# A change to a kernel

A Trainium2 kernel in Tile for eight cores. Each change is traced through the code before it is run; then its result is given, and at the end why.

## The inputs

From the reference program:

~~~python
kernel_name = 'mk_macaron_d1_jaxref_r4_709d52'
~~~

The reference program's inputs, by name, type and shape, before any split over the cores:

~~~text
L0_attn_hidden_states: bfloat16 [1, 2048, 512]
L0_attn_Wq: bfloat16 [512, 768]
L0_attn_Wk: bfloat16 [512, 768]
L0_attn_Wv: bfloat16 [512, 768]
L0_attn_Wa: bfloat16 [512, 6]
L0_attn_Wb: bfloat16 [512, 6]
L0_attn_Wg: bfloat16 [512, 768]
L0_attn_Wo: bfloat16 [768, 512]
L0_attn_conv_q: bfloat16 [768, 4]
L0_attn_conv_k: bfloat16 [768, 4]
L0_attn_conv_v: bfloat16 [768, 4]
L0_attn_rms_w: bfloat16 [128]
L0_ffn_gate_w: bfloat16 [8, 512]
L0_ffn_gate_b: bfloat16 [8]
L0_ffn_bias: bfloat16 [8]
L0_ffn_w1: bfloat16 [8, 352, 512]
L0_ffn_b1: bfloat16 [8, 352]
L0_ffn_w2: bfloat16 [8, 512, 352]
L0_ffn_b2: bfloat16 [8, 512]
~~~

## The kernel

This version passes the check below. Parts that the changes do not touch are left out, as marked.

~~~python
import math
from contextlib import ExitStack
import ml_dtypes
import numpy as np
import concourse.bass as bass
from concourse import mybir
from concourse.libnrt import PhysicalAddress
from concourse.replica_groups import get_dma_mask_from_physical, logical_to_physical_core_id
FP32 = mybir.dt.float32
BF16 = mybir.dt.bfloat16
U32 = mybir.dt.uint32
ACT = mybir.ActivationFunctionType
# ... lines 13 to 15 left out
T = 256
D = 512
E = 8
H = 352
EH = E * H
NJ = EH // 128
MAGIC = 12582912.0
EPS = 1e-5
# ... lines 24 to 29 left out
def _consts():
    bf = ml_dtypes.bfloat16
    sel = np.zeros((128, 3, 2, 128), np.float32)
    for i in range(3):
        for h in range(2):
            cols = slice(64 * h, 64 * h + 64)
            sel[2 * i + h, i, 0, cols] = 1.0
            sel[32 + 2 * i + h, i, 0, cols] = 1.0
            sel[64 + 2 * i + h, i, 1, cols] = 1.0
    selE = np.zeros((8, 8, 128), np.float32)
    for e in range(E):
        selE[e, e] = 1.0
# ... lines 42 to 47 left out
    cf[:, 130] = EPS
# ... lines 49 to 62 left out
    return idb.astype(bf), sel.astype(bf), selE.astype(bf), cf, carry, halo.astype(bf)
def kernel(tc, ins, outs):
# ... lines 65 to 71 left out
    selE_d = nc.inline_tensor(selE_np, name="selE_tab")
# ... lines 73 to 75 left out
    with ExitStack() as es:
        cst = es.enter_context(tc.tile_pool(name="cst", bufs=1))
        wp = es.enter_context(tc.tile_pool(name="wp", bufs=1))
        act = es.enter_context(tc.tile_pool(name="act", bufs=1))
        wk = es.enter_context(tc.tile_pool(name="wk", bufs=2))
        ps = es.enter_context(tc.tile_pool(name="ps", bufs=4, space=bass.MemoryType.PSUM))
        pst = es.enter_context(tc.tile_pool(name="pst", bufs=2, space=bass.MemoryType.PSUM))
        psy = es.enter_context(tc.tile_pool(name="psy", bufs=1, space=bass.MemoryType.PSUM))
# ... lines 84 to 86 left out
        hbuf = cst.tile([24, D], BF16, name="hbuf")
        cbuf = cst.tile([9, 8, 128], FP32, name="cbuf")
        every = act.tile([128, 7, 2, D], BF16, name="every")
# ... lines 90 to 93 left out
        s_w2, s_halo, s_carry = cc.sems
        es.enter_context(tc.manual_schedule(engines={ENG.PE, ENG.Pool, ENG.DVE, ENG.Activation}))
        x0 = act.tile([128, 2, D], BF16, name="x0")
        xv = x_d[0].rearrange("(t p) d -> p t d", p=128)
        w1n = raww.tile([128, NJ, D], BF16, name="w1n")
        w1v = g("ffn_w1")[:, :, :].rearrange("e h d -> (e h) d").rearrange("(j p) d -> p j d", p=128)
        idt = cst.tile([128, 258], BF16, name="idt")
        ident = idt[:, 0:128]
        nident = idt[:, 128:256]
# ... lines 103 to 113 stand in the diff
        nc.scalar.dma_start(out=w1n[:, 0:2], in_=w1v[:, 0:2])
        nc.sync.dma_start(out=w1n[:, 2:6], in_=w1v[:, 2:6])
        nc.scalar.dma_start(out=w2o[:], in_=g("ffn_w2")[:, :, :].rearrange("e p h -> p e h"))
        nc.sync.dma_start(out=cf[:], in_=cf_d[:, :])
        nhalf = cst.tile([128, 1], FP32, name="nhalf")
# ... lines 119 to 131 stand in the diff
        hsel = cst.tile([24, 3], BF16, name="hsel")
        cmask = cst.tile([128, 9], FP32, name="cmask")
        sel = cst.tile([128, 3, 2, 128], BF16, name="sel")
        for i, n in enumerate(("q", "k", "v")):
            nc.sync.dma_start(
                out=cw[:, i], in_=g("attn_conv_" + n)[:, :].rearrange("(i p e) k -> p i e k", i=3, p=128)
            )
        for i, n in enumerate(("Wa", "Wb")):
            nc.sync.dma_start(out=wab[:, i], in_=g("attn_" + n)[:, :].rearrange("(k p) c -> p k c", p=128))
        for b in range(2):
            nc.sync.dma_start(out=rw[64 * b : 64 * b + 64], in_=g("attn_rms_w")[:].rearrange("(p e) -> p e", e=2))
        nc.sync.dma_start(out=sel[:], in_=sel_d[:, :, :, :])
        nc.sync.dma_start(out=idt[:, 128:258], in_=id_d[:, 128:258])
# ... lines 145 to 181 stand in the diff
        w2s = raww.tile([128, 11, 128], BF16, name="w2s")
        w2of = w2o[:].rearrange("p e h -> p (e h)")
        def prep_w2(lo, hi):
            p = pst.tile([128, 1024], BF16, tag="pt", name="pt")
            for j in range(lo, hi):
                nc.tensor.transpose(p[:, (j - lo) * 128 : (j - lo + 1) * 128], w2of[:, j * 128 : (j + 1) * 128], ident)
            nc.scalar.copy(w2s[:, lo:hi], p[:, 0 : 128 * (hi - lo)].rearrange("p (j d) -> p j d", d=128))
        w2v = w2T[:].rearrange("p (q h) j d -> p q h j d", h=2)
        gwT = cst.tile([128, 4, 8], BF16, name="gwT")
        b1T = cst.tile([128, NJ], FP32, name="b1T")
        def prep_small():
            p_ = pst.tile([128, 1024], BF16, tag="pt", name="pt")
            for k in range(4):
                nc.tensor.transpose(p_[:, k * 8 : k * 8 + 8], gw_n[:, k * 128 : (k + 1) * 128], ident[0:8, 0:8])
            nc.tensor.transpose(p_[:, 32:54], b1n[:], ident[0:22, 0:22])
            nc.vector.tensor_copy(out=b1T[:], in_=p_[:, 32:54])
            nc.vector.tensor_copy(out=gwT[:].rearrange("p k e -> p (k e)"), in_=p_[:, 0:32])
        class Gate:
            def scores(self, xnT):
                sc = ps.tile([128, 2, 8], FP32, tag="ps", name="sc")
# ... lines 202 to 215 stand in the diff
                    nc.vector.max(m8[:, t], s[:, t])
                dd = wk.tile([128, 2, 1], FP32, tag="dd", name="dd")
                nc.vector.tensor_sub(dd[:], m8[:, :, 0:1], m8[:, :, 1:2])
                self.th = wk.tile([128, 2, 1], FP32, tag="th", name="th")
                nc.scalar.activation(self.th[:], dd[:], ACT.Tanh, scale=0.5)
                for t in range(2):
                    nc.vector.max_index(i8[:, t], m8[:, t], s[:, t])
                self.i8 = i8
            def onehot(self):
                idf = wk.tile([128, 2, 2], FP32, tag="idf", name="idf")
                nc.vector.tensor_copy(out=idf[:], in_=self.i8[:, :, 0:2])
                self.eq = wk.tile([128, 2, 2, 8], FP32, tag="eq", name="eq")
                nc.vector.tensor_tensor(
                    out=self.eq[:],
                    in0=cf[:, 136:144].unsqueeze(1).unsqueeze(1).to_broadcast([128, 2, 2, 8]),
                    in1=idf[:].unsqueeze(3).to_broadcast([128, 2, 2, 8]),
                    op=ALU.is_equal,
                )
                self.gg = wk.tile([128, 2, 2], FP32, tag="gg", name="gg")
                for u, v in ((0, 0.25), (1, -0.25)):
                    nc.vector.tensor_scalar(
                        out=self.gg[:, :, u : u + 1], in0=self.th[:], scalar1=v, scalar2=0.25, op0=ALU.mult, op1=ALU.add
                    )
# ... lines 239 to 251 stand in the diff
                p = ps.tile([128, 2, T], FP32, tag="ps", name="pb")
                for u in range(2):
                    nc.tensor.matmul(p[:, u], lhsT=selE[:, e + u], rhs=self.combT[:], start=True, stop=True)
                if e % 4 == 0:
                    nc.scalar.copy(self.cbt[:, e : e + 2], p[:])
                else:
                    nc.vector.tensor_copy(out=self.cbt[:, e : e + 2], in_=p[:])
        def scale_h(h, cbt, j):
            e0 = j * 128 // H
            e1 = (j * 128 + 127) // H
            if e0 == e1:
                nc.vector.tensor_mul(h[:, j], h[:, j], cbt[:, e0])
                return
            b = e1 * H - j * 128
            if b == 32:
                nc.vector.tensor_mul(h[0:32, j], h[0:32, j], cbt[0:32, e0])
                nc.vector.tensor_mul(h[32:64, j], h[32:64, j], cbt[32:64, e1])
                nc.vector.tensor_mul(h[64:128, j], h[64:128, j], cbt[64:128, e1])
            elif b == 64:
                nc.vector.tensor_mul(h[0:64, j], h[0:64, j], cbt[0:64, e0])
                nc.vector.tensor_mul(h[64:128, j], h[64:128, j], cbt[64:128, e1])
            else:
                assert b == 96
                nc.vector.tensor_mul(h[0:64, j], h[0:64, j], cbt[0:64, e0])
                nc.vector.tensor_mul(h[64:96, j], h[64:96, j], cbt[64:96, e0])
                nc.vector.tensor_mul(h[96:128, j], h[96:128, j], cbt[96:128, e1])
        phs = {}
        def up_mm(j, xnT, s=slice(0, T)):
            if j not in phs:
                phs[j] = ps.tile([128, T], FP32, tag="ps", name="ph")
            for k in range(4):
                nc.tensor.matmul(
                    phs[j][:, s], lhsT=w1T[:, k, j * 128 : (j + 1) * 128], rhs=xnT[:, k, s], start=(k == 0), stop=(k == 3)
                )
        def up_act(j, h):
            nc.scalar.activation(h[:, j], phs.pop(j)[:], ACT.Silu, bias=b1T[:, j : j + 1])
        def down(t, h, y, lo, hi):
            for j in range(lo, hi):
                nc.tensor.matmul(
                    y[:],
                    lhsT=h[:, j, t * 128 : (t + 1) * 128],
                    rhs=w2v[:, :, j // 11, j % 11, :],
# ... lines 294 to 302 stand in the diff
            for _ in range(n):
                nc.tensor.matmul(p[:], lhsT=wz[:, 0:128], rhs=wz[:], start=True, stop=True)
        def send(oc, n, t, c):
            for arm in tc.SwitchCoreId([ENG.Pool], n=256):
                rank = arm.logical % 8
                peers = [logical_to_physical_core_id(arm.logical - rank + r, arm.node_id_4) for r in range(8)]
                masks = [get_dma_mask_from_physical(q, peers[0]) for q in peers]
                if rank == 0:
                    oc.wait_entry_barrier(synchronizes=[every[:, :, t, c]])
                    oc.wait_inc(oc.sems[n], sum(bin(m).count("1") for m in masks[1:]), acquire=[every[:, :, t, c]])
                    continue
                dst = PhysicalAddress.from_phys(peers[0], node_id=arm.node_id_4)
                oc.remote_dma(
                    every[:, rank - 1, t, c],
                    x3[:, t, c],
                    remote_sem=oc.sems[n],
                    pid=dst.pnc,
# ... lines 320 to 341 stand in the diff
        def ldw(nm):
            t = wp.tile([128, 4, 768], BF16, name=nm)
            nc.gpsimd.dma_start(out=t[:], in_=g("attn_" + nm)[:, :].rearrange("(k p) c -> p k c", p=128))
            return t
        wk_, wq, wv, wg = ldw("Wk"), ldw("Wq"), ldw("Wv"), ldw("Wg")
        wo = wp.tile([128, 3, 2, D], BF16, name="wo")
        nc.gpsimd.dma_start(out=wo[:], in_=g("attn_Wo")[:, :].rearrange("(i p e) n -> p i e n", i=3, p=128))
        nc.gpsimd.memset(every[:], 0.0)
# ... lines 350 to 386 stand in the diff
            in_=cwf[:].rearrange("p c k -> p (c k)").unsqueeze(2).to_broadcast([128, 48, 128]),
            pattern=[[0, 48], [-1, 128]],
            compare_op=ALU.is_equal,
            fill=0.0,
            base=0,
            channel_multiplier=1,
        )
        wabx = cst.tile([128, 4, 128], BF16, name="wabx")
        nc.gpsimd.memset(wabx[:], 0.0)
        nc.gpsimd.tensor_copy(out=wabx[:, :, 0:6], in_=wab[:, 0])
        nc.gpsimd.tensor_copy(out=wabx[:, :, 32:38], in_=wab[:, 0])
        nc.gpsimd.tensor_copy(out=wabx[:, :, 64:70], in_=wab[:, 1])
        zer = cst.tile([64, T], BF16, name="zer")
        nc.gpsimd.memset(zer[:], 0.0)
# ... lines 401 to 407 stand in the diff
        nc.gpsimd.memset(cd[:], 0.0)
        rwf = cst.tile([128, 2], FP32, name="rwf")
        nc.gpsimd.tensor_copy(out=rwf[:], in_=rw[:])
        wes.close()
# ... lines 412 to 424 stand in the diff
        cc.wait_inc(s_halo, inc, acquire=[hbuf[:]])
# ... lines 426 to 438 stand in the diff
            pv = p[:, 0 : 3 * n].rearrange("p (c n) -> p c n", c=3)
            for u in range(3):
                w, off = srcs[3 * grp + u]
                end = 256 * (off // 256 + 1)
                for k in range(4):
                    nc.tensor.matmul(pv[:, u], lhsT=w[:, k, off:end:2], rhs=xT[:, k, lo:hi], start=(k == 0), stop=(k == 3))
            dst = raw[:, 3 * grp : 3 * grp + 3, lo:hi]
            if eng == "act":
                nc.scalar.copy(dst, pv)
            else:
                nc.vector.tensor_copy(out=dst, in_=pv)
        sg = att.tile([128, 3, 2, T], BF16, name="sg")
        def gate(i, t):
            s = slice(128 * t, 128 * t + 128)
            p = ps.tile([128, 2, 128], FP32, tag="ps", name="pg")
# ... lines 454 to 461 left out
                    )
            nc.scalar.activation(sg[:, i, :, s], p[:], ACT.Silu)
        for grp in range(4):
            proj(grp, 131, 259, "act")
        p = ps.tile([128, 4, 4], FP32, tag="ps", name="phl")
        for k in range(4):
            nc.tensor.matmul(p[:, k, 0:3], lhsT=hbuf[:, k * 128 : (k + 1) * 128], rhs=hsel[:], start=True, stop=True)
        for i in range(3):
# ... lines 470 to 484 stand in the diff
        nc.vector.tensor_copy(out=abT[:], in_=al32[:])
        nc.vector.tensor_sub(abT[32:64], al32[32:64], abT[32:64])
        csb = att.tile([128, 3, 2, T], BF16, name="csb")
        alS = att.tile([128, 3, T], FP32, name="alS")
        be = att.tile([128, 3, T], BF16, name="be")
        pk = att.tile([128, 9], FP32, name="pk")
# ... lines 491 to 497 stand in the diff
                    )
            u = wk.tile([128, T], FP32, tag="u", bufs=3, name="u")
            nc.scalar.activation(u[:], p[:, 0:T], ACT.Copy, scale=cf[:, 128:129])
            us[i] = u
        def reduce_angle(i):
            u = us[i]
            kk = wk.tile([128, T], FP32, tag="kk", name="kk")
            nc.vector.tensor_scalar_add(kk[:], u[:], MAGIC)
            r = wk.tile([128, T], FP32, tag="r", bufs=3, name="r")
            nc.vector.scalar_tensor_tensor(
                out=r[:], in0=kk[:], scalar=MAGIC, in1=u[:], op0=ALU.subtract, op1=ALU.subtract
            )
            rs_[i] = r
        def trig(i):
            r = rs_[i]
            ra = wk.tile([128, T], FP32, tag="ra", name="ra")
# ... lines 514 to 540 stand in the diff
        vv = att.tile([128, 3, 2, T], BF16, name="vv")
        def vconv(i):
# ... lines 543 to 557 stand in the diff
        def write(i):
            p = ps.tile([128, 2, T], FP32, tag="ps", name="pw")
            nc.tensor.matmul(p[:, 0], lhsT=ident, rhs=mm[:, 0, i, 0], start=True, stop=False)
            nc.tensor.matmul(p[:, 0], lhsT=nident, rhs=mm[:, 1, i, 1], start=False, stop=True)
            nc.tensor.matmul(p[:, 1], lhsT=ident, rhs=mm[:, 0, i, 1], start=True, stop=False)
            nc.tensor.matmul(p[:, 1], lhsT=ident, rhs=mm[:, 1, i, 0], start=False, stop=True)
            return p
        def scan(i, p):
            for e in range(2):
# ... lines 567 to 607 stand in the diff
        inc = cc.remote_dma_broadcast_einops(cbuf[:], pkT[:], remote_sem=s_carry, repeat="R p f -> S p R f")
# ... lines 609 to 616 stand in the diff
        nc.vector.tensor_copy(
            out=ca[:, :, 1:9].rearrange("p (i e) r -> p i e r", e=2),
            in_=p[:, :, 6:9].rearrange("p r c -> p c r").unsqueeze(2).to_broadcast([128, 3, 2, 8]),
        )
        cr = att.tile([128, 6, 9], FP32, name="cr")
        nc.vector.tensor_tensor_scan(
            cr[:].rearrange("p c r -> p (c r)"),
            ca[:].rearrange("p c r -> p (c r)"),
            cd[:].rearrange("p c r -> p (c r)"),
            initial=0.0,
            op0=ALU.mult,
            op1=ALU.add,
        )
        nc.vector.tensor_mul(cr[:], cr[:], cmask[:].unsqueeze(1).to_broadcast([128, 6, 9]))
        carry = att.tile([128, 6], FP32, name="carry")
        nc.vector.reduce_sum(carry[:], cr[:], axis=mybir.AxisListType.X)
        cce.close()
        ot = att.tile([128, 3, 2, T], BF16, name="ot")
        sq = hh[:, 12 * T : 18 * T].rearrange("p (i e t) -> p i e t", i=3, e=2)
        og = att.tile([128, 3, 2, T], BF16, name="og")
        pss = ps.tile([128, 2, 6], FP32, tag="ps", name="pss")
        for i in range(3):
            for e in range(2):
                nc.vector.scalar_tensor_tensor(
                    out=ot[:, i, e],
                    in0=pal[i][:, 0:T],
                    scalar=carry[:, 2 * i + e : 2 * i + e + 1],
                    in1=loc[:, i, e],
                    op0=ALU.mult,
                    op1=ALU.add,
                )
            nc.scalar.activation(sq[:, i], ot[:, i], ACT.Square)
            for t in range(2):
                for e in range(2):
                    nc.tensor.matmul(
                        pss[:, t, 2 * i : 2 * i + 2],
                        lhsT=sq[:, i, e, t * 128 : (t + 1) * 128],
                        rhs=blk2,
# ... lines 655 to 674 stand in the diff
            s = slice(128 * t, 128 * t + 128)
            p = ps.tile([128, 3, 128], FP32, tag="ps", name="prb")
            for i in range(3):
                nc.tensor.matmul(p[:, i], lhsT=sel[:, i, 0], rhs=rr[:, s], start=True, stop=True)
            if t == 0:
                b = p
            else:
# ... lines 682 to 700 stand in the diff
        NF = 3
        for j in range(NF):
            up_mm(j, xnT, slice(0, 128))
        transpose_tile(xn[1], xnT[:, :, 128:256])
        for j in range(NF):
            up_mm(j, xnT, slice(128, 256))
# ... lines 707 to 712 stand in the diff
            if j == NF:
                gt.scores(xnT)
            if j == NF + 1:
                gt.pick()
            if j == NF + 2:
                gt.onehot()
                gt.weigh()
            if j == 9:
                gt.comb()
            if j in (10, 11, 12, 13):
                gt.bcast(2 * (j - 10))
            if j >= 13:
                while done < j:
                    scale_h(h, gt.cbt, done)
                    done += 1
                    if j < NJ - 1 and done % 4 == 0:
                        break
        while done < NJ:
            scale_h(h, gt.cbt, done)
            done += 1
# ... lines 733 to 748 stand in the diff
                nc.tensor.matmul(
                    y[:, c],
                    lhsT=h[:, j, 128:256],
                    rhs=w2v[:, 2 * n : 2 * n + 2, j // 11, j % 11, :],
                    start=False,
                    stop=(j == NJ - 1),
                )
            finish_part(1 + n, 1, c, y)
~~~

## The check

Each version is built for the chip and then run in the instruction-level simulator with its race detector on. The run must end, and the outputs must be finite and agree with the reference within bounds. A version can fail by a data race, a semaphore race, a deadlock, NaN or inf, wrong values, a read of memory that it has not written, or a refusal by the build. The simulator fills memory that was never written with NaN and refuses most reads of bytes that still belong to an earlier tile. Tile gives a tile its slot at its first write; tiles of one tag take their slots in the order in which the code first writes them, while other ready work may be reordered; a deadlock over slots is found when the kernel is built.

## Change 1, to the kernel above

~~~diff
--- before.py
+++ after.py
@@ -103,11 +103,16 @@
         blk2 = idt[:, 256:258]
         w2o = raww.tile([128, 4, H], BF16, name="w2o")
         gw_n = cst.tile([8, D], BF16, name="gw_n")
-        gb = cst.tile([1, 16], BF16, name="gb")
+        gb = cst.tile([128, 2, 8], BF16, name="gb")
         b1n = cst.tile([22, 128], BF16, name="b1n")
-        b2 = cst.tile([8, D], BF16, name="b2")
+        b2 = cst.tile([128, D], BF16, name="b2")
         cf = cst.tile([128, 144], FP32, name="cf")
-        selE = cst.tile([8, 8, 128], BF16, name="selE")
+        selE = cst.tile([128, 8, 128], BF16, name="selE")
+        cmz = cst.tile([128, 2, 128], BF16, name="cmz")
+        wz = cst.tile([128, 512], BF16, name="wz")
+        nc.vector.memset(wz[:], 1.0)
+        nc.vector.memset(cmz[:], 0.0)
+        nc.vector.memset(selE[:], 0.0)
         nc.sync.dma_start(out=x0[:, 0], in_=xv[:, 0])
         nc.scalar.dma_start(out=idt[:, 0:128], in_=id_d[:, 0:128])
         nc.sync.dma_start(out=x0[:, 1], in_=xv[:, 1])
@@ -119,13 +124,11 @@
         nc.gpsimd.memset(nhalf[:], -0.5)
         nc.gpsimd.dma_start(out=gw_n[:], in_=g("ffn_gate_w")[:, :])
         nc.gpsimd.dma_start(out=b1n[:], in_=g("ffn_b1")[:, :].flatten().rearrange("(j p) -> j p", p=128))
-        nc.gpsimd.dma_start(out=gb[:, 0:8], in_=g("ffn_gate_b")[:].rearrange("(o e) -> o e", o=1))
-        nc.gpsimd.dma_start(out=gb[:, 8:16], in_=g("ffn_bias")[:].rearrange("(o e) -> o e", o=1))
         nc.sync.dma_start(out=w1n[:, 6:11], in_=w1v[:, 6:11])
         nc.sync.dma_start(out=w1n[:, 11:16], in_=w1v[:, 11:16])
-        nc.sync.dma_start(out=selE[:], in_=selE_d[:, :, :])
+        nc.sync.dma_start(out=selE[0:8], in_=selE_d[:, :, :])
         nc.sync.dma_start(out=w1n[:, 16:22], in_=w1v[:, 16:22])
-        nc.sync.dma_start(out=b2[:], in_=g("ffn_b2")[:, :])
+        nc.sync.dma_start(out=b2[0:8], in_=g("ffn_b2")[:, :])
         wab = cst.tile([128, 2, 4, 6], BF16, name="wab")
         cw = cst.tile([128, 3, 3, 2, 4], BF16, name="cw")
         rw = cst.tile([128, 2], BF16, name="rw")
@@ -145,37 +148,40 @@
         pid = nc.sync.partition_id()
         nc.sync.dma_start(out=hsel[:], in_=halo_d[bass.ds(pid, 1), :, :].rearrange("o p k -> p (o k)"))
         nc.sync.dma_start(out=cmask[:], in_=carry_d[bass.ds(pid, 1), :, :].rearrange("o p k -> p (o k)"))
-        ones = cst.tile([1, 128], BF16, name="ones")
-        wz = cst.tile([128, 512], BF16, name="wz")
-        nc.vector.memset(wz[:], 1.0)
-        nc.vector.memset(ones[:], 1.0)
         dum = cst.tile([8, 4], BF16, name="dum")
-        nc.scalar.activation(dum[0:1, 0:1], ones[:, 0:1], ACT.Silu)
-        def layernorm(xin, xn):
-            st = wk.tile([128, 6], FP32, tag="st", name="st")
-            nc.vector.bn_stats(st[:], xin)
-            mv = wk.tile([128, 2], FP32, tag="mv", name="mv")
-            nc.vector.bn_aggr(mv[:], st[:])
-            ve = wk.tile([128, 1], FP32, tag="ve", name="ve")
-            nc.vector.tensor_scalar_add(ve[:], mv[:, 1:2], EPS)
-            rs = wk.tile([128, 1], FP32, tag="rs", name="rs")
-            nc.gpsimd.tensor_tensor(out=rs[:], in0=ve[:], in1=nhalf[:], op=ALU.pow)
-            nc.vector.tensor_scalar(
-                out=xn, in0=xin, scalar1=mv[:, 0:1], scalar2=rs[:, 0:1], op0=ALU.subtract, op1=ALU.mult
-            )
+        nc.scalar.activation(dum[:, 0:1], wz[0:8, 0:1], ACT.Silu)
+        class LN:
+            def __init__(self, xin):
+                self.xin = xin
+            def stats(self):
+                st = wk.tile([128, 6], FP32, tag="st", name="st")
+                nc.vector.bn_stats(st[:], self.xin)
+                self.mv = wk.tile([128, 2], FP32, tag="mv", name="mv")
+                nc.vector.bn_aggr(self.mv[:], st[:])
+                ve = wk.tile([128, 1], FP32, tag="ve", name="ve")
+                nc.vector.tensor_scalar_add(ve[:], self.mv[:, 1:2], EPS)
+                self.rs = wk.tile([128, 1], FP32, tag="rs", name="rs")
+                nc.gpsimd.tensor_tensor(out=self.rs[:], in0=ve[:], in1=nhalf[:], op=ALU.pow)
+            def apply(self, xn):
+                nc.vector.tensor_scalar(
+                    out=xn, in0=self.xin, scalar1=self.mv[:, 0:1], scalar2=self.rs[:, 0:1], op0=ALU.subtract, op1=ALU.mult
+                )
+        def split_hl(y, hi, lo):
+            nc.scalar.copy(hi, y)
+            nc.vector.tensor_sub(lo, y, hi)
         def transpose_tile(xn, dst):
             p = pst.tile([128, 1024], BF16, tag="pt", name="pt")
             for k in range(4):
                 nc.tensor.transpose(p[:, k * 128 : (k + 1) * 128], xn[:, k * 128 : (k + 1) * 128], ident)
             nc.vector.tensor_copy(out=dst, in_=p[:, 0:512].rearrange("p (k t) -> p k t", k=4))
         w1T = wp.tile([128, 4, EH], BF16, name="w1T")
-        def prep_w1(j):
+        def prep_w1(j, eng=None):
             p = pst.tile([128, 1024], BF16, tag="pt", name="pt")
             for k in range(4):
                 nc.tensor.transpose(p[:, k * 128 : (k + 1) * 128], w1n[:, j, k * 128 : (k + 1) * 128], ident)
             dst = w1T[:, :, j * 128 : (j + 1) * 128]
             src = p[:, 0:512].rearrange("p (k t) -> p k t", k=4)
-            if j % 3 == 2:
+            if (eng or ("act" if j % 3 == 2 else "dve")) == "act":
                 nc.scalar.copy(dst, src)
             else:
                 nc.vector.tensor_copy(out=dst, in_=src)
@@ -202,14 +208,12 @@
                 for t in range(2):
                     for k in range(4):
                         nc.tensor.matmul(
-                            sc[:, t], lhsT=xnT[:, k, t * 128 : (t + 1) * 128], rhs=gwT[:, k], start=(k == 0), stop=False
+                            sc[:, t], lhsT=xnT[:, k, t * 128 : (t + 1) * 128], rhs=gwT[:, k], start=(k == 0), stop=(k == 3)
                         )
-                    nc.tensor.matmul(sc[:, t], lhsT=ones[:], rhs=gb[:, 0:8], start=False, stop=False)
-                    nc.tensor.matmul(sc[:, t], lhsT=ones[:], rhs=gb[:, 8:16], start=False, stop=True)
                 self.sc = sc
             def pick(self):
                 s = wk.tile([128, 2, 8], FP32, tag="s", name="s")
-                nc.vector.tensor_copy(out=s[:], in_=self.sc[:])
+                nc.vector.tensor_add(s[:], self.sc[:], gsum[:].unsqueeze(1).to_broadcast([128, 2, 8]))
                 m8 = wk.tile([128, 2, 8], FP32, tag="m8", name="m8")
                 i8 = wk.tile([128, 2, 8], U32, tag="i8", name="i8")
                 for t in range(2):
@@ -239,13 +243,12 @@
             def weigh(self):
                 em = wk.tile([128, 2, 2, 8], FP32, tag="em", name="em")
                 nc.vector.tensor_mul(em[:], self.eq[:], self.gg[:].unsqueeze(3).to_broadcast([128, 2, 2, 8]))
-                self.cm = wk.tile([128, 2, 8], BF16, tag="cm", name="cm")
-                nc.vector.tensor_add(self.cm[:], em[:, :, 0], em[:, :, 1])
+                nc.vector.tensor_add(cmz[:, :, 0:8], em[:, :, 0], em[:, :, 1])
             def comb(self):
-                self.combT = wk.tile([8, T], BF16, tag="combT", name="combT")
-                p = ps.tile([8, 1024], BF16, tag="ps", name="pc")
+                self.combT = wk.tile([128, T], BF16, tag="combT", name="combT")
+                p = ps.tile([128, 1024], BF16, tag="ps", name="pc")
                 for t in range(2):
-                    nc.tensor.transpose(p[:, t * 128 : (t + 1) * 128], self.cm[:, t], ident)
+                    nc.tensor.transpose(p[:, t * 128 : (t + 1) * 128], cmz[:, t], ident)
                 nc.vector.tensor_copy(out=self.combT[:], in_=p[:, 0:256])
                 self.cbt = act.tile([128, E, T], BF16, tag="cbt", name="cbt")
             def bcast(self, e):
@@ -294,9 +297,11 @@
                     start=False,
                     stop=(j == NJ - 1),
                 )
-        def ytile(t, combT):
+        def ytile(t, combT, res):
             y = psy.tile([128, D], FP32, tag=f"y{t}", name=f"y{t}")
             nc.tensor.matmul(y[:], lhsT=combT[:, t * 128 : (t + 1) * 128], rhs=b2[:], start=True, stop=False)
+            for r in res:
+                nc.tensor.matmul(y[:], lhsT=ident, rhs=r, start=False, stop=False)
             return y
         def warm(n):
             p = pst.tile([128, 512], FP32, tag="pt", name="pwarm")
@@ -320,22 +325,32 @@
                     routing_id=dst.rid,
                     dma_engine_mask=masks[rank],
                 )
-        x1 = act.tile([128, 2, D], FP32, name="x1")
         xnT = act.tile([128, 4, T], BF16, tag="xnT", name="xnT")
         xn = [wk.tile([128, D], BF16, tag="xn", name="xn") for t in range(2)]
-        for t in range(2):
-            layernorm(x0[:, t], xn[t][:])
-        warm(9)
-        prep_w1(0)
-        prep_w1(1)
-        transpose_tile(xn[0], xnT[:, :, 0:128])
         h = act.tile([128, NJ, T], BF16, tag="h", name="h")
         gt = Gate()
         done = 0
+        ln = [LN(x0[:, t]) for t in range(2)]
+        ln[0].stats()
+        ln[1].stats()
+        nc.gpsimd.dma_start(out=gb[:, 0], in_=g("ffn_gate_b")[:].rearrange("(o e) -> o e", o=1).to_broadcast([128, 8]))
+        nc.gpsimd.dma_start(out=gb[:, 1], in_=g("ffn_bias")[:].rearrange("(o e) -> o e", o=1).to_broadcast([128, 8]))
+        nc.gpsimd.memset(b2[:], 0.0)
+        ln[0].apply(xn[0][:])
+        warm(8)
+        prep_w1(0, "act")
+        prep_w1(1, "act")
+        transpose_tile(xn[0], xnT[:, :, 0:128])
+        ln[1].apply(xn[1][:])
+        up_mm(0, xnT, slice(0, 128))
+        up_mm(1, xnT, slice(0, 128))
         transpose_tile(xn[1], xnT[:, :, 128:256])
-        up_mm(0, xnT)
+        prep_w1(2, "dve")
+        up_mm(0, xnT, slice(128, 256))
+        up_mm(1, xnT, slice(128, 256))
+        prep_w1(3, "dve")
+        up_mm(2, xnT)
         prep_w2(0, 6)
-        up_mm(1, xnT)
         prep_w2(6, 11)
         inc = cc.remote_dma_broadcast_einops(w2T[:], w2s[:], remote_sem=s_w2, repeat="R p j f -> S p R j f")
         cc.wait_inc(s_w2, inc, acquire=[w2T[:]])
@@ -350,37 +365,39 @@
         prep_small()
         up_act(0, h)
         up_act(1, h)
-        prep_w1(2)
-        prep_w1(3)
-        gt.scores(xnT)
-        for j in range(2, NJ):
+        gsum = cst.tile([128, 8], FP32, name="gsum")
+        nc.vector.tensor_add(gsum[:], gb[:, 0], gb[:, 1])
+        up_act(2, h)
+        prep_w1(4)
+        for j in range(3, NJ):
             if j + 2 < NJ:
                 prep_w1(j + 2)
             up_mm(j, xnT)
             up_act(j, h)
-            if j == 2:
+            if j == 3:
+                gt.scores(xnT)
                 gt.pick()
-            if j == 3:
+            if j == 4:
                 gt.onehot()
-            if j == 4:
+            if j == 5:
                 gt.weigh()
-            if j == 6:
+            if j == 7:
                 gt.comb()
-            if j in (7, 8, 9, 10):
-                gt.bcast(2 * (j - 7))
-            if j >= 10:
-                while done < j:
-                    scale_h(h, gt.cbt, done)
-                    done += 1
-                    if j < NJ - 1 and done % 3 == 0:
-                        break
+            if j in (8, 9, 10, 11):
+                gt.bcast(2 * (j - 8))
+            if j >= 11:
+                for _ in range(2):
+                    if done < j:
+                        scale_h(h, gt.cbt, done)
+                        done += 1
         while done < NJ:
             scale_h(h, gt.cbt, done)
             done += 1
         cwf = cst.tile([128, 12, 4], FP32, name="cwf")
-        nc.gpsimd.tensor_copy(out=cwf[:, 0:3], in_=cw[:, 1, :, 0])
-        nc.gpsimd.tensor_scalar(out=cwf[:, 3:6], in0=cw[:, 0, :, 0], scalar1=-1.0, scalar2=None, op0=ALU.mult)
-        nc.gpsimd.tensor_copy(out=cwf[:, 6:12], in_=cw[:, 2].rearrange("p i e k -> p (i e) k"))
+        cwv = cwf[:].rearrange("p (i c) k -> p i c k", c=4)
+        nc.gpsimd.tensor_copy(out=cwv[:, :, 0], in_=cw[:, 1, :, 0])
+        nc.gpsimd.tensor_scalar(out=cwv[:, :, 1], in0=cw[:, 0, :, 0], scalar1=-1.0, scalar2=None, op0=ALU.mult)
+        nc.gpsimd.tensor_copy(out=cwv[:, :, 2:4], in_=cw[:, 2])
         diag = wp.tile([128, 12, 4, 128], BF16, name="diag")
         nc.gpsimd.affine_select(
             out=diag[:].rearrange("p c k m -> p (c k) m"),
@@ -401,7 +418,8 @@
         cmT = cst.tile([128, T], BF16, name="cmT")
         nc.gpsimd.memset(cmT[:], 0.0)
         rr = cst.tile([128, T], BF16, name="rr")
-        nc.gpsimd.memset(rr[:], 0.0)
+        r12 = cst.tile([128, 2, 128], BF16, name="r12")
+        nc.gpsimd.memset(r12[:], 0.0)
         ca = cst.tile([128, 6, 9], FP32, name="ca")
         cd = cst.tile([128, 6, 9], FP32, name="cd")
         nc.gpsimd.memset(ca[:], 0.0)
@@ -412,13 +430,15 @@
         att = es.enter_context(tc.tile_pool(name="att", bufs=1, reuse_waits="tile"))
         xT = att.tile([128, 4, T + 3], BF16, name="xT")
         xn2 = att.tile([128, 2, D], BF16, name="xn2")
-        def ln2(t, y):
-            nc.vector.tensor_add(x1[:, t], y[:], x0[:, t])
-            layernorm(x1[:, t], xn2[:, t])
-        y1 = ytile(1, gt.combT)
-        y0 = ytile(0, gt.combT)
+        x1h = act.tile([128, 2, D], BF16, name="x1h")
+        x1l = act.tile([128, 2, D], BF16, name="x1l")
+        y1 = ytile(1, gt.combT, [x0[:, 1]])
+        y0 = ytile(0, gt.combT, [x0[:, 0]])
         down(1, h, y1, 0, NJ)
-        ln2(1, y1)
+        ln = LN(y1[:])
+        ln.stats()
+        ln.apply(xn2[:, 1])
+        split_hl(y1[:], x1h[:, 1], x1l[:, 1])
         inc = cc.remote_dma_broadcast_einops(
             hbuf[:], xn2[125:128, 1], remote_sem=s_halo, repeat="R p f -> S (R p) f"
         )
@@ -426,13 +446,11 @@
         down(0, h, y0, 0, 14)
         transpose_tile(xn2[:, 1], xT[:, :, 3 + 128 : 3 + 256])
         down(0, h, y0, 14, NJ)
-        ln2(0, y0)
+        ln = LN(y0[:])
+        ln.stats()
+        ln.apply(xn2[:, 0])
         raw = att.tile([128, 12, T + 3], BF16, name="raw")
-        srcs = (
-            [(wk_, 256 * i) for i in range(3)]
-            + [(wq, 256 * i) for i in range(3)]
-            + [(wv, 256 * i + e) for i in range(3) for e in range(2)]
-        )
+        srcs = [c for i in range(3) for c in ((wk_, 256 * i), (wq, 256 * i), (wv, 256 * i), (wv, 256 * i + 1))]
         def proj(grp, lo, hi, eng):
             p = ps.tile([128, 512], FP32, tag="ps", name="pr")
             n = hi - lo
@@ -470,15 +488,14 @@
             gate(i, 1)
         nc.vector.tensor_copy(out=xT[:, :, 0:3], in_=p[:, :, 0:3])
         transpose_tile(xn2[:, 0], xT[:, :, 3:131])
+        warm(2)
         proj(0, 0, 131, "dve")
-        proj(1, 0, 131, "act")
         pab = ps.tile([128, T], FP32, tag="ps", name="pab")
         for k in range(4):
             nc.tensor.matmul(pab[:], lhsT=wabx[:, k], rhs=xT[:, k, 3:], start=(k == 0), stop=(k == 3))
         th = att.tile([128, T], FP32, name="tha")
         nc.scalar.activation(th[:], pab[:], ACT.Tanh, scale=0.5)
-        proj(2, 0, 131, "dve")
-        proj(3, 0, 131, "act")
+        proj(1, 0, 131, "act")
         al32 = att.tile([128, T], FP32, name="al32")
         nc.vector.tensor_scalar(out=al32[:], in0=th[:], scalar1=0.5, scalar2=0.5, op0=ALU.mult, op1=ALU.add)
         abT = att.tile([128, T], BF16, name="abT")
@@ -491,7 +508,7 @@
         us, rs_ = {}, {}
         def angle(i):
             p = ps.tile([128, 512], FP32, tag="ps", name="pd")
-            for n, c in enumerate((i, 3 + i)):
+            for n, c in enumerate((4 * i, 4 * i + 1)):
                 for k in range(4):
                     nc.tensor.matmul(
                         p[:, 0:T], lhsT=diag[:, c, k], rhs=raw[:, c, k : k + T], start=(n == 0 and k == 0), stop=(n == 1 and k == 3)
@@ -514,27 +531,6 @@
             nc.scalar.activation(ra[:], r[:], ACT.Abs)
             nc.scalar.activation(csb[:, i, 1], r[:], ACT.Sin, scale=-2 * math.pi)
             nc.scalar.activation(csb[:, i, 0], ra[:], ACT.Sin, scale=-2 * math.pi, bias=cf[:, 129:130])
-        angle(0)
-        pb = psy.tile([128, 2, T], FP32, tag="y0", name="pbe")
-        pa = psy.tile([128, 2, T], FP32, tag="y1", name="pal")
-        for i in range(2):
-            nc.tensor.matmul(pb[:, i], lhsT=sel[:, i, 1], rhs=abT[:], start=True, stop=True)
-        for i in range(2):
-            nc.tensor.matmul(pa[:, i], lhsT=sel[:, i, 0], rhs=abT[:], start=True, stop=True)
-        angle(1)
-        nc.scalar.copy(be[:, 0:2], pb[:])
-        reduce_angle(0)
-        nc.vector.tensor_copy(out=alS[:, 0:2], in_=pa[:])
-        trig(0)
-        reduce_angle(1)
-        angle(2)
-        pb2 = psy.tile([128, 2, T], FP32, tag="y0", name="pbe2")
-        nc.tensor.matmul(pb2[:, 1], lhsT=sel[:, 2, 1], rhs=abT[:], start=True, stop=True)
-        nc.tensor.matmul(pb2[:, 0], lhsT=sel[:, 2, 0], rhs=abT[:], start=True, stop=True)
-        trig(1)
-        nc.scalar.copy(be[:, 2], pb2[:, 1])
-        reduce_angle(2)
-        trig(2)
         hh = act.tile([128, NJ * T], BF16, tag="h", name="hh")
         mm = hh[:, 0 : 12 * T].rearrange("p (m i e t) -> p m i e t", m=2, i=3, e=2)
         loc = att.tile([128, 3, 2, T], FP32, name="loc")
@@ -543,15 +539,9 @@
             p = ps.tile([128, 2, T], FP32, tag="ps", name="pv")
             for e in range(2):
                 for k in range(4):
-                    c = 6 + 2 * i + e
+                    c = 4 * i + 2 + e
                     nc.tensor.matmul(p[:, e], lhsT=diag[:, c, k], rhs=raw[:, c, k : k + T], start=(k == 0), stop=(k == 3))
             return p
-        def rotate(i, p, eng_v, eng_b):
-            if eng_v == "act":
-                nc.scalar.copy(vv[:, i], p[:])
-            else:
-                nc.vector.tensor_copy(out=vv[:, i], in_=p[:])
-            eng_b.tensor_mul(csb[:, i], csb[:, i], be[:, i].unsqueeze(1).to_broadcast([128, 2, T]))
         def mix(i):
             for m in range(2):
                 nc.vector.tensor_mul(mm[:, m, i], vv[:, i], csb[:, i, m].unsqueeze(1).to_broadcast([128, 2, T]))
@@ -567,41 +557,68 @@
                 nc.vector.tensor_tensor_scan(
                     loc[:, i, e], alS[:, i], p[:, e], initial=0.0, op0=ALU.mult, op1=ALU.add
                 )
+        angle(0)
+        pb = psy.tile([128, 2, T], FP32, tag="y0", name="pbe")
+        pa = psy.tile([128, 2, T], FP32, tag="y1", name="pal")
+        for i in range(2):
+            nc.tensor.matmul(pb[:, i], lhsT=sel[:, i, 1], rhs=abT[:], start=True, stop=True)
+        for i in range(2):
+            nc.tensor.matmul(pa[:, i], lhsT=sel[:, i, 0], rhs=abT[:], start=True, stop=True)
+        nc.scalar.copy(be[:, 0:2], pb[:])
+        pv = vconv(0)
+        proj(2, 0, 131, "act")
+        reduce_angle(0)
+        nc.vector.tensor_copy(out=vv[:, 0], in_=pv[:])
+        trig(0)
+        split_hl(y0[:], x1h[:, 0], x1l[:, 0])
+        angle(1)
+        nc.scalar.copy(alS[:, 0:2], pa[:])
+        proj(3, 0, 131, "act")
+        nc.vector.tensor_mul(csb[:, 0], csb[:, 0], be[:, 0].unsqueeze(1).to_broadcast([128, 2, T]))
+        mix(0)
+        reduce_angle(1)
+        angle(2)
+        trig(1)
+        w0 = write(0)
+        scan(0, w0)
+        pv = vconv(1)
+        nc.scalar.copy(vv[:, 1], pv[:])
+        nc.gpsimd.tensor_mul(csb[:, 1], csb[:, 1], be[:, 1].unsqueeze(1).to_broadcast([128, 2, T]))
+        reduce_angle(2)
+        trig(2)
+        pb2 = psy.tile([128, 2, T], FP32, tag="y0", name="pbe2")
+        nc.tensor.matmul(pb2[:, 1], lhsT=sel[:, 2, 1], rhs=abT[:], start=True, stop=True)
+        nc.tensor.matmul(pb2[:, 0], lhsT=sel[:, 2, 0], rhs=abT[:], start=True, stop=True)
+        nc.scalar.copy(be[:, 2], pb2[:, 1])
+        pv = vconv(2)
+        nc.scalar.copy(vv[:, 2], pv[:])
+        nc.gpsimd.tensor_mul(csb[:, 2], csb[:, 2], be[:, 2].unsqueeze(1).to_broadcast([128, 2, T]))
+        nc.scalar.copy(alS[:, 2], pb2[:, 0])
+        mix(1)
         cum32 = att.tile([64, T], FP32, name="cum32")
         nc.vector.tensor_tensor_scan(cum32[:], al32[0:64], zer[:], initial=1.0, op0=ALU.mult, op1=ALU.add)
         nc.vector.tensor_copy(out=cmT[0:64], in_=cum32[:])
         nc.vector.tensor_sub(cmT[32:64], cum32[32:64], cmT[32:64])
-        pv = vconv(0)
-        rotate(0, pv, "dve", nc.vector)
-        pv = vconv(1)
-        rotate(1, pv, "act", nc.gpsimd)
-        nc.vector.tensor_copy(out=alS[:, 2], in_=pb2[:, 0])
-        pv = vconv(2)
-        rotate(2, pv, "act", nc.gpsimd)
-        mix(0)
+        w1_ = write(1)
+        scan(1, w1_)
         pc3 = pst.tile([128, 512], FP32, tag="pt", name="pc3")
         for i in range(3):
             nc.tensor.matmul(pc3[:, i : i + 1], lhsT=sel[:, i, 0], rhs=cmT[:, T - 1 : T], start=True, stop=True)
-        w0 = write(0)
         gate(0, 0)
-        mix(1)
-        w1_ = write(1)
-        scan(0, w0)
+        mix(2)
+        nc.vector.tensor_copy(out=pk[:, 6:9], in_=pc3[:, 0:3])
+        w2_ = write(2)
+        scan(2, w2_)
         gate(1, 0)
-        mix(2)
-        w2_ = write(2)
-        scan(1, w1_)
-        nc.vector.tensor_copy(out=pk[:, 6:9], in_=pc3[:, 0:3])
-        scan(2, w2_)
         gate(2, 0)
         nc.scalar.activation(dum[:, 1:2], sg[0:8, 2, 1, 0:1], ACT.Sqrt, scale=0.0)
         nc.vector.tensor_copy(out=pk[:, 0:6], in_=loc[:].rearrange("p i e t -> p (i e) t")[:, :, T - 1])
         pal = []
         for i in range(3):
-            pa = (psy if i < 2 else pst).tile([128, 512], FP32, tag=("y0", "y1", "pt")[i], name="pcm")
+            pa = ps.tile([128, 512], FP32, tag="ps", name="pcm")
             nc.tensor.matmul(pa[:, 0:T], lhsT=sel[:, i, 0], rhs=cmT[:], start=True, stop=True)
             pal.append(pa)
-        p = ps.tile([9, 128], FP32, tag="ps", name="pk9")
+        p = pst.tile([9, 128], FP32, tag="pt", name="pk9")
         nc.tensor.transpose(p[:], pk[:], cf[:, 0:128])
         pkT = att.tile([9, 128], FP32, name="pkT")
         nc.vector.tensor_copy(out=pkT[:], in_=p[:])
@@ -609,8 +626,14 @@
         cc.wait_inc(s_carry, inc, acquire=[cbuf[:]])
         for e in range(2):
             nc.vector.tensor_scalar(out=wo[:, :, e], in0=wo[:, :, e], scalar1=rwf[:, e : e + 1], scalar2=None, op0=ALU.mult)
-        warm(14)
-        p = ps.tile([128, 8, 9], FP32, tag="ps", name="pcb")
+        yo = []
+        for t in range(2):
+            y = psy.tile([128, D], FP32, tag=f"y{t}", name=f"yo{t}")
+            nc.tensor.matmul(y[:], lhsT=ident, rhs=x1h[:, t], start=True, stop=False)
+            nc.tensor.matmul(y[:], lhsT=ident, rhs=x1l[:, t], start=False, stop=False)
+            yo.append(y)
+        warm(12)
+        p = pst.tile([128, 8, 9], FP32, tag="pt", name="pcb")
         for r_ in range(8):
             nc.tensor.transpose(p[:, r_], cbuf[:, r_], cf[0:9, 0:9])
         nc.vector.tensor_copy(out=cd[:, :, 1:9], in_=p[:, :, 0:6].rearrange("p r c -> p c r"))
@@ -655,20 +678,19 @@
                         start=(e == 0),
                         stop=(e == 1),
                     )
-            if i < 2:
-                warm(2)
+            warm(2)
         ms = att.tile([128, 2, 6], FP32, name="ms")
         nc.scalar.activation(ms[:], pss[:], ACT.Sqrt, scale=1.0 / 128, bias=cf[:, 130:131])
         nc.scalar.activation(dum[:, 2:3], ms[0:8, 0, 0:1], ACT.Silu)
         nc.vector.tensor_mul(og[:, 0], ot[:, 0], sg[:, 0])
         nc.vector.tensor_mul(og[:, 1], ot[:, 1], sg[:, 1])
-        r12 = att.tile([128, 2, 6], BF16, name="r12")
         with nc.allow_low_precision(reason="bf16 operand of the output projection"):
-            nc.vector.reciprocal(r12[:], ms[:])
-        p = pst.tile([8, 1024], BF16, tag="pt", name="prt")
+            nc.vector.reciprocal(r12[:, :, 0:6], ms[:])
+        p = pst.tile([128, 1024], BF16, tag="pt", name="prt")
         for t in range(2):
-            nc.tensor.transpose(p[0:6, t * 128 : (t + 1) * 128], r12[:, t], ident)
-        nc.vector.tensor_copy(out=rr[0:6], in_=p[0:6, 0:256])
+            nc.tensor.transpose(p[:, t * 128 : (t + 1) * 128], r12[:, t], ident)
+        warm(1)
+        nc.vector.tensor_copy(out=rr[:], in_=p[:, 0:256])
         nc.vector.tensor_mul(og[:, 2], ot[:, 2], sg[:, 2])
         rbS = att.tile([128, 3, 128], BF16, name="rbS")
         for t in range(2):
@@ -682,19 +704,25 @@
                 b = rbS
                 nc.scalar.copy(rbS[:], p[:])
             nc.vector.tensor_mul(og[:, :, :, s], og[:, :, :, s], b[:].unsqueeze(2).to_broadcast([128, 3, 2, 128]))
-        x2 = act.tile([128, 2, D], FP32, name="x2")
+        warm(1)
+        x2h = act.tile([128, 2, D], BF16, name="x2h")
+        x2l = act.tile([128, 2, D], BF16, name="x2l")
         xnT = act.tile([128, 4, T], BF16, tag="xnT", name="xnT2")
         xn = [wk.tile([128, D], BF16, tag="xn", name="xn") for t in range(2)]
+        lns = []
         for t in range(2):
-            y = psy.tile([128, D], FP32, tag=f"y{t}", name=f"y{t}")
+            y = yo[t]
             for i in range(3):
                 for e in range(2):
                     nc.tensor.matmul(
-                        y[:], lhsT=og[:, i, e, t * 128 : (t + 1) * 128], rhs=wo[:, i, e], start=(i + e == 0), stop=(i + e == 3)
+                        y[:], lhsT=og[:, i, e, t * 128 : (t + 1) * 128], rhs=wo[:, i, e], start=False, stop=(i + e == 3)
                     )
-            nc.vector.tensor_add(x2[:, t], y[:], x1[:, t])
-            layernorm(x2[:, t], xn[t][:])
-        warm(10)
+            lns.append(LN(y[:]))
+        lns[0].stats()
+        lns[0].apply(xn[0][:])
+        lns[1].stats()
+        lns[1].apply(xn[1][:])
+        warm(4)
         x3 = act.tile([128, 2, D], BF16, name="x3")
         h = act.tile([128, NJ, T], BF16, tag="h", name="h2")
         transpose_tile(xn[0], xnT[:, :, 0:128])
@@ -707,6 +735,8 @@
             up_act(j, h)
         gt = Gate()
         done = 0
+        for t in range(2):
+            split_hl(yo[t][:], x2h[:, t], x2l[:, t])
         for j in range(NF, NJ):
             up_mm(j, xnT)
             up_act(j, h)
@@ -733,16 +763,19 @@
         oc = es.enter_context(tc.collective(replica_groups=[list(range(8))], shared_outs=[every[:]], sems=3))
         ov = out[0].rearrange("(r t p) d -> t p r d", t=2, p=128)
         def finish_part(n, t, c, y):
-            nc.vector.tensor_add(x3[:, t, c], y[:, c], x2[:, t, c])
+            nc.vector.tensor_copy(out=x3[:, t, c], in_=y[:, c])
             send(oc, n, t, c)
             nc.scalar.dma_start(out=ov[t][:, 0, c], in_=x3[:, t, c])
             nc.sync.dma_start(out=ov[t][:, 1:8, c], in_=every[:, :, t, c])
-        y0 = ytile(0, gt.combT)
+        y0 = ytile(0, gt.combT, [x2h[:, 0], x2l[:, 0]])
         down(0, h, y0, 0, NJ)
         finish_part(0, 0, slice(0, D), y0)
-        y1 = ytile(1, gt.combT)
-        y1b = psy.tile([128, D], FP32, tag="y0", name="y1b")
-        nc.tensor.matmul(y1b[:, 256:512], lhsT=gt.combT[:, 128:256], rhs=b2[:, 256:512], start=True, stop=False)
+        y1 = psy.tile([128, D], FP32, tag="y1", name="y1")
+        y1b = ps.tile([128, D], FP32, tag="ps", name="y1b")
+        for y, c in ((y1, slice(0, 256)), (y1b, slice(256, 512))):
+            nc.tensor.matmul(y[:, c], lhsT=gt.combT[:, 128:256], rhs=b2[:, c], start=True, stop=False)
+            nc.tensor.matmul(y[:, c], lhsT=ident, rhs=x2h[:, 1, c], start=False, stop=False)
+            nc.tensor.matmul(y[:, c], lhsT=ident, rhs=x2l[:, 1, c], start=False, stop=False)
         for n, y in ((0, y1), (1, y1b)):
             c = slice(256 * n, 256 * n + 256)
             for j in range(NJ):
~~~

### Trace

1. The diff, hunk by hunk.
- Constants: `gb` becomes [128,2,8], `b2` [128,D], `selE` [128,8,128]; `cmz` is new; `wz` moves up. `cmz` and `selE` are zeroed on VectorE.
- DMAs: the two `gb` loads leave this place; `selE[0:8]` and `b2[0:8]` are loaded on sync.
- Helpers: `layernorm` becomes `LN.stats/apply`; `split_hl` is new; `prep_w1` takes an engine; `ones` is gone.
- Gate: the bias matmuls go, and `gsum` is added in `pick`; `cmz` replaces `cm`; `combT` has 128 rows.
- `ytile` adds the residual by identity matmuls, in tags `y0`/`y1`.
- Head: new order, `gb` broadcasts, `memset(b2[:], 0.0)`, and `ph` tiles 0 to 2 held in tag `ps`.
- First FFN loop starts at 3; the `cwf`, `raw` and `srcs` index order changes; `r12` moves to cst.
- Second layernorm reads `y1`, `y0` in PSUM; `x1h`/`x1l` replace `x1`.
- Attention middle is reordered; `pbe`, `pal`, `pbe2` stay in tags `y0`/`y1`; `pcm` moves to `ps`, `pk9` and `pcb` to `pt`.
- Tail: `yo` in `y0`/`y1`, seeded early; `x2h`/`x2l`; `y1b` moves to `ps`.

2. Constants. `selE` is cleared by `nc.vector.memset(selE[:], 0.0)` and only then loaded by `dma_start(out=selE[0:8], ...)`, so rows 0 to 7 keep the table and rows 8 to 127 are zero. `cmz[:, :, 0:8]` is overwritten in `weigh`; columns 8 to 127 stay zero, so the transpose gives `combT` zero rows there. `dum[:, 0:1]` is 8 rows, as is `wz[0:8, 0:1]`. This closes.

3. `b2` does not follow the same order. The trace has `nc.sync.dma_start(out=b2[0:8], in_=g("ffn_b2")[:, :])` first, and `nc.gpsimd.memset(b2[:], 0.0)` only after `ln[1].stats()`. Could the DMA still land last? The two overlap on rows 0 to 7, so dependency tracking puts the later-traced memset behind the DMA. `ytile` then reads zeros in all 128 rows, and the `ffn_b2` term is lost in both FFNs. This would be a value fault for any nonzero bias of enough size; the inputs are not printed, so the size is open. There is no unordered access here.

4. Head slots. `ps` has 4 slots. `up_mm(0)`, `up_mm(1)` and `up_mm(2)` hold three; `up_act(0..2)` frees them with no later PE result needed beyond `prep_small`, which uses `pt`. The loop at j=3 takes one slot for `ph`, then `sc`. Two halves of one `ph` bank: the second half starts with `start=True` at k=0 on columns 128 to 255 after the first half's group has ended. The Trainium skill says in its PSUM page that this clears bits and not data, so the finished columns survive. `prep_w1(3)` precedes `up_mm(3)`, and `prep_w1(4)` precedes j=4. This closes.

5. Gate bias. `gb[:, 0]` and `gb[:, 1]` are filled by DMA before `gsum` is formed, and `gsum` is written before `pick` runs at j=3. `pick` has one PSUM input (`sc`) and one SBUF input, which VectorE may take. The scale loop at j>=11 begins after `bcast` at j=8 has made experts 0 and 1; at j=11 h chunks 0 and 1 need experts 0 only (128*2 < 352). From j=11 two chunks a trip, with `done < j`, need at most expert 5 within the first few trips, and all `bcast` calls end at j=11. This closes.

6. Index changes. `srcs` is now per head pair (k, q, v even, v odd). `angle` uses `4*i` and `4*i+1`; `vconv` uses `4*i+2+e`. `cwv[:, :, 0]` holds k, `cwv[:, :, 1]` the negated q, `cwv[:, :, 2:4]` v. These match. `proj(0)` fills channels 0 to 2 and `proj(1)` 3 to 5, so `vconv(0)`, which needs 2 and 3, is covered; `angle(1)` needs 4 and 5; `vconv(1)` needs 6 and 7, after `proj(2)`; `angle(2)` needs 8 and 9, after `proj(3)`. This closes.

7. Tags `y0` and `y1`, one slot each. `y1` of the first FFN is last read by `split_hl(y1[:], x1h[:, 1], x1l[:, 1])`, before the halo exchange, and `pal` takes that slot much later. No conflict there.
For `y0` the order in the code is:
- `ln.stats()` and `ln.apply(xn2[:, 0])` read it;
- `angle(0)`;
- `pb = psy.tile([128, 2, T], FP32, tag="y0", name="pbe")`, first written by the matmuls `pb[:, i]`;
- `nc.scalar.copy(be[:, 0:2], pb[:])`;
- `vconv(0)`, `proj(2, 0, 131, "act")`, `reduce_angle(0)`, the `vv[:, 0]` copy, `trig(0)`;
- `split_hl(y0[:], x1h[:, 0], x1l[:, 0])`, which reads the FFN tile `y0` again.
Is that name still the FFN tile? Between `ytile(0, ...)` and this line nothing rebinds `y0`; `pb` and `pa` are other names. So it is.

8. What the slot rule makes of this. A tile's release depends on all of its accessors, and `pbe` gets the slot only at its first write, after the release of `y0`. So the PE matmul into `pb` waits for both instructions of `split_hl`: `nc.scalar.copy(hi, y)` and `nc.vector.tensor_sub(lo, y, hi)`.
Can those run first? `tc.manual_schedule(engines={ENG.PE, ENG.Pool, ENG.DVE, ENG.Activation})` names PE, VectorE and ScalarE, which by its name keeps them in written order.
ScalarE: the `hi` copy is behind `nc.scalar.copy(be[:, 0:2], pb[:])`, which reads what the blocked matmul writes. Cycle: `pb` matmul, `be` copy, `hi` copy, release of `y0`, `pb` matmul.
VectorE: the `tensor_sub` is behind `tensor_copy(out=vv[:, 0], in_=pv[:])`, and `pv` comes from `vconv(0)`, queued on PE behind the same matmul. A second cycle.
The removed code had no such read: `ln2(0, y0)` consumed `y0` into `x1` before `pbe` was written.

9. Would some slack break the cycle? The pool `psy` has `bufs=1`, so tag `y0` has no second slot. The other tags fill the rest: 4 + 2 + 2 banks make 8. The cycle depends on no timing, DMA or core number.

10. Remaining places, briefly. `pcm` takes three `ps` slots held until `ot`, and `pss` the fourth; `prb` follows after the `ms` read. `pk9`, `pcb`, `warm` rotate through `pt`, each read before its successor needs the slot. `yo[0]` follows `pbe2`, whose last reader `alS[:, 2]` is earlier. `y1b` in `ps` is alone in its bank, so its `start=True` clears no other group.

11. Weighing. Two faults stand. The later `memset` of `b2` would drop a bias, visible only in a finished run. The read of `y0` after its slot's next tenant is written closes a wait cycle on every schedule that keeps the written engine order, and it is met when the kernel is built. The forecast is that the build reports a deadlock over tag `y0`, before any value is compared.

Verdict before the run: it deadlocks (chance of passing: 3 in 100).

### Result

The version deadlocked.

~~~text
concourse.bass_interp.DeadlockException: Deadlock detected!
Tile pbe_895 (needed by I-897, InstMatmult from kernel.py::564) is waiting for a slot of tag 'y0' of pool 'psy' (bufs=1); all of that tag's slots are held by y0_659.
If the tiles on a line above must be live at the same time, raise bufs= for their tag or give some of them another tag.
Core 0, ins I-898, InstMatmult from kernel.py::564 deadlocked waiting for instruction I-897, InstMatmult from kernel.py::564 to start in instruction I-898
Core 0, ins I-899, InstMatmult from kernel.py::566 deadlocked waiting for instruction I-898, InstMatmult from kernel.py::564 to start in instruction I-899
Core 0, ins I-900, InstMatmult from kernel.py::566 deadlocked waiting for instruction I-899, InstMatmult from kernel.py::566 to start in instruction I-900
Core 0, ins I-901, InstTensorCopy from kernel.py::567 deadlocked waiting for instruction I-897, InstMatmult from kernel.py::564 to complete in instruction I-901
Core 0, ins I-901, InstTensorCopy from kernel.py::567 deadlocked waiting for instruction I-898, InstMatmult from kernel.py::564 to complete in instruction I-901
Core 0, ins I-903, InstMatmult from kernel.py::543 deadlocked waiting for instruction I-900, InstMatmult from kernel.py::566 to start in instruction I-903
Core 0, ins I-904, InstMatmult from kernel.py::543 deadlocked waiting for instruction I-903, InstMatmult from kernel.py::543 to start in instruction I-904
Core 0, ins I-905, InstMatmult from kernel.py::543 deadlocked waiting for instruction I-904, InstMatmult from kernel.py::543 to start in instruction I-905
Core 0, ins I-907, InstMatmult from kernel.py::543 deadlocked waiting for instruction I-906, InstMatmult from concourse/kernel
~~~

## Trying a fix

Step 8 found it: `pbe_895` (I-897) waits for tag 'y0', held by `y0_659`, whose `split_hl` sits behind the `be` copy I-901. That split must precede the first `pb` write. Step 3's late `b2` memset, the same slip of order, moves before its DMA.

~~~diff
--- before.py
+++ after.py
@@ -129,4 +129,5 @@
         nc.sync.dma_start(out=selE[0:8], in_=selE_d[:, :, :])
         nc.sync.dma_start(out=w1n[:, 16:22], in_=w1v[:, 16:22])
+        nc.gpsimd.memset(b2[:], 0.0)
         nc.sync.dma_start(out=b2[0:8], in_=g("ffn_b2")[:, :])
         wab = cst.tile([128, 2, 4, 6], BF16, name="wab")
@@ -336,5 +337,4 @@
         nc.gpsimd.dma_start(out=gb[:, 0], in_=g("ffn_gate_b")[:].rearrange("(o e) -> o e", o=1).to_broadcast([128, 8]))
         nc.gpsimd.dma_start(out=gb[:, 1], in_=g("ffn_bias")[:].rearrange("(o e) -> o e", o=1).to_broadcast([128, 8]))
-        nc.gpsimd.memset(b2[:], 0.0)
         ln[0].apply(xn[0][:])
         warm(8)
@@ -558,4 +558,5 @@
                     loc[:, i, e], alS[:, i], p[:, e], initial=0.0, op0=ALU.mult, op1=ALU.add
                 )
+        split_hl(y0[:], x1h[:, 0], x1l[:, 0])
         angle(0)
         pb = psy.tile([128, 2, T], FP32, tag="y0", name="pbe")
@@ -571,5 +572,4 @@
         nc.vector.tensor_copy(out=vv[:, 0], in_=pv[:])
         trig(0)
-        split_hl(y0[:], x1h[:, 0], x1l[:, 0])
         angle(1)
         nc.scalar.copy(alS[:, 0:2], pa[:])
~~~

Both reads of `y0` now stand ahead of `angle(0)` on ScalarE and VectorE and need only earlier work, so tag `y0` frees before `pbe`. `b2` rows 0 to 7 keep the bias and the rest stay zero. No tile or byte is added. The four `ps` slots, three `pcm` and one `pss`, and the two `pt` slots recount without a cycle. A numeric or left-out-line fault hidden behind the deadlock remains the risk. Chance of passing: 86 in 100.

The patched version passed the check.

The passing run confirms that splitting `y0` before `pbe` is first written removes the deadlock; the patched version was not run on a chip. The patch cures the fault for the check. It gives up the later place of this split, so both its instructions now precede `angle(0)`. Directly after `ln.apply(xn2[:, 0])`, as for `y1`, is another place. The try's words that the split must precede the first `pb` write are stricter than the rule: both cycles are also gone if the `hi` copy is written before the `be` copy on ScalarE and the `tensor_sub` before the `vv[:, 0]` copy on VectorE. The moved `b2` memset was not tested alone, so its effect is not proven.

## Why change 1 failed

The rule comes from the check: a tile takes its slot at its first write, and by then the last use of the slot's previous tile must be able to finish without it. Before the change `ln2(0, y0)` made the only read of `y0`, ahead of `pbe`. For `b2`, a whole-tile memset traced after a load of part of it is ordered behind that load and wipes it; no run showed this in a value.

On a chip. The build stops while the instructions are being ordered, so no program exists and nothing reaches a chip.

The trace in hindsight. Step 8 decided it, with step 7 showing that `y0` is not rebound. Step 8 took the meaning of `manual_schedule` from its name. One side remark is false. Step 10 says of `pk9`, `pcb`, `warm` "each read before its successor needs the slot", but the printed `warm` only writes its tile `pwarm`; nothing there reads it, and release waits on its matmuls alone.

Step 3 named a second fault, the memset of `b2` written after the load of `b2[0:8]`. In the patched version the memset stands before that load. The deadlock stopped the build before any value was compared, so the size of its effect on the outputs stays open.

To carry over. When a change adds a later read of a tile, find the tile of the same tag that next needs its slot, which in a one-slot tag is the next one in written order. Check that no engine must finish work fed by the new tile, or work queued in written order behind its first write, before it reaches the last read of the old one.
